# A change to a kernel

A Trainium2 kernel in raw Bass. Each change is traced through the code before it is run; then its result is given, and at the end why.

## The inputs

The reference program's inputs, by name, type and shape:

~~~text
L0_attn_x: float32 [2, 2048, 256]
L0_attn_Wq1: float32 [256, 256]
L0_attn_Wq2: float32 [256, 256]
L0_attn_Wk1: float32 [256, 256]
L0_attn_Wk2: float32 [256, 256]
L0_attn_Wv: float32 [256, 512]
L0_attn_Wo: float32 [512, 256]
L0_attn_lq1: float32 [16, 16]
L0_attn_lk1: float32 [16, 16]
L0_attn_lq2: float32 [16, 16]
L0_attn_lk2: float32 [16, 16]
L0_ffn_w1_w: float32 [1024, 256]
L0_ffn_w1_s: float32 [1024]
L0_ffn_w2_w: float32 [1024, 256]
L0_ffn_w2_s: float32 [1024]
L0_ffn_h1_w: float32 [1024, 1024]
L0_ffn_h1_s: float32 [1024]
L0_ffn_h2_w: float32 [1024, 1024]
L0_ffn_h2_s: float32 [1024]
L0_ffn_w3_w: float32 [256, 1024]
L0_ffn_w3_s: float32 [256]
~~~

## The kernel

This version passes the check below. Parts that the changes do not touch are left out, as marked.

~~~python
import math
from contextlib import ExitStack
import concourse.bass as bass
from concourse import mybir
F32 = mybir.dt.float32
F32R = mybir.dt.float32r
BF16 = mybir.dt.bfloat16
I32 = mybir.dt.int32
ACT = mybir.ActivationFunctionType
ALU = mybir.AluOpType
AXIS = mybir.AxisListType
BATCH, SEQ, EMBED = 2, 2048, 256
HEADS, HEAD_DIM = 16, 16
VALUE_DIM = 2 * HEAD_DIM
HIDDEN = 1024
TOKENS = BATCH * SEQ
PARTS = 128
TILE = 512
SUBS = TILE // PARTS
TILES = TOKENS // TILE
BLOCKS = TOKENS // PARTS
EC = EMBED // PARTS
HC = HIDDEN // PARTS
VC = HEADS * VALUE_DIM // PARTS
KEY_BLOCKS = SEQ // PARTS
QUERY_TILES = SEQ // TILE
# ... lines 27 to 31 left out
SCORE_ROWS = 3 * HEAD_DIM
SHIFT_ROWS = 2
STACK_ROWS = SCORE_ROWS + SHIFT_ROWS
HALF_ROWS = 64
ONES_ROW = 32
KINDS = ("q1", "q2", "k1", "k2")
CHUNK = HIDDEN
FFN_CHUNKS = {"w1t": (0, 2), "w2t": (2, 4), "h1t": (4, 12), "h2t": (12, 20), "w3t": (20, 22)}
CHUNKS = 22
EARLY_CHUNKS = 7
LAYERS = 2 * HC
# ... lines 43 to 48 left out
def layer_kernel(nc, x, xt, wqk, wv, wo, lq1, lk1, lq2, lk2, ffn, scales, s3, out):
    qk_raw = nc.dram_tensor("qk_raw", (2, EMBED, 2, TOKENS), F32, kind="Internal").ap()
# ... lines 51 to 53 left out
    diffs = nc.dram_tensor("diffs", (BLOCKS, PARTS, HEADS, VALUE_DIM), F32, kind="Internal").ap()
    with ExitStack() as ctx:
        def sb(name, shape, dt=F32):
            return ctx.enter_context(nc.sbuf_tensor(name, shape, dt))
        keep = dict(
            scales=sb("scales", [PARTS, 4, HC]), counts=sb("counts", [PARTS, 2 * CHUNKS]), wide_col=sb("wide_col", [PARTS, 2]),
            s3=sb("s3", [PARTS, EMBED]),
            ident=sb("ident", [PARTS, PARTS]), neg_lam=sb("neg_lam", [PARTS, HEADS]),
            bound=sb("bound", [PARTS, 2]), exact=sb("exact", [PARTS, 1], I32), wide=sb("wide", [PARTS, 1], I32),
            low_rows=sb("low_rows", [PARTS, 2]), shift_row=sb("shift_row", [PARTS, 1]), safe_row=sb("safe_row", [PARTS, 1]),
# ... lines 64 to 68 left out
        sems, finish_credits = finish_sems(finish)
        max_sems, max_credits = maximum_sems(finish)
        attn_sems, attn_credits = attention_sems(finish)
        with nc.sbuf_tensor("ffn_f", [PARTS, CHUNKS, CHUNK], F32) as whole_w:
# ... lines 73 to 126 left out
class Room:
# ... lines 128 to 133 left out
    def sb(self, name, shape, dt=F32):
        return self.ctx.enter_context(self.nc.sbuf_tensor(f"{self.phase}_{name}", shape, dt))
    def twins(self, name, shape):
        with self.nc.sbuf_tensor(f"{self.phase}_{name}_raw", shape, F32) as raw:
# ... lines 138 to 148 left out
def project_programs(nc, sem_room, keep, rounded, heads, xt_in, wqk_in, wv_in, lam_in, ffn, ffn_s, qk_raw, values, shift, ones, later_credits):
    scales, s3 = ffn_s
    M_TILES = len(KINDS) * EC
    BANKS = 4
# ... lines 153 to 155 left out
    LAST = TILES - 1
# ... lines 157 to 160 left out
        v_sb = [room.sb(f"v{u}", [PARTS, HEADS, SUBS, VALUE_DIM]) for u in range(2)]
# ... lines 162 to 177 left out
        ident = keep["ident"]
# ... lines 179 to 199 left out
        exp_done = sem_room.sem("exp_done")
# ... lines 201 to 395 left out
                        nc.vector.scalar_tensor_tensor(keep["neg_lam"][:, :], lam_exp[:, 1, :], -LAM_INIT, lam_exp[:, 0, :], ALU.add, ALU.subtract).then_inc(lam_done, 1)
# ... lines 397 to 473 left out
PIECE = TILE
# ... lines 475 to 487 left out
    heads = dict(
        q_raw=[], q=[], k_raw=[], k=[], v=[],
        spare=room.sb("spare", [PARTS, 2, PIECE], F32R),
    )
# ... lines 492 to 496 left out
        raw, stack = room.twins(f"{name}{u}", [PARTS, TOKENS])
# ... lines 498 to 504 left out
MAX_CHUNKS = [(qb, s, c) for qb in range(KEY_BLOCKS) for s in range(2) for c in range(qb // SUBS + 1)]
MAX_BANKS = 4
MAX_CUTS = 3
MAX_STORES = 2 * 16
def maximum_sems(room):
    sems = {name: room.sem(f"max_{name}") for name in
            ("const_done", "loaded", "halved", "scored", "bank_free", "reduced", "row_ready", "transposed", "cut", "stored", "first_loaded", "maximised")}
    credits = [(sems["bank_free"], MAX_BANKS), (sems["scored"], 1), (sems["cut"], MAX_CUTS), (sems["stored"], MAX_STORES), (sems["transposed"], 1)]
    return sems, credits
def maximum_programs(nc, keep, sems, heads, qk_raw, shift, ones, values_copied):
    CHUNKS = MAX_CHUNKS
    NCH = len(CHUNKS)
    BANKS = MAX_BANKS
# ... lines 518 to 522 left out
    const_done, loaded, halved, scored, bank_free, reduced, row_ready, transposed, cut, stored, first_loaded, maximised = (
        sems[name] for name in ("const_done", "loaded", "halved", "scored", "bank_free", "reduced", "row_ready", "transposed", "cut", "stored", "first_loaded", "maximised"))
# ... lines 525 to 575 left out
                    nc.tensor.transpose(t_ps[:, :], row_max[:, :], keep["ident"][:, :]).then_inc(transposed, 1)
# ... lines 577 to 608 left out
PROBS = 4
# ... lines 610 to 612 left out
def split_buffers(nc):
    with Room(nc, "split") as room:
        early = early_buffers(room)
        split = finish_buffers(room, early)
# ... lines 617 to 621 left out
def early_buffers(room):
    def split(name, shape):
        return [room.sb(f"{name}{k}", shape, F32R) for k in range(2)]
    early = dict(normed_t=split("normed_t", [PARTS, VC * PARTS]), heads=room.sb("heads", [PARTS, SUBS, HEADS * VALUE_DIM]),
# ... lines 626 to 629 left out
        early[name] = room.sb(name, [PARTS, SUBS * HEADS])
    early["norm"] = norm_buffers(room, "mid")
    return early
def norm_buffers(room, which):
    return dict(
        stats=room.sb(f"{which}_stats", [PARTS, SUBS, 6]), mean_var=room.sb(f"{which}_mean_var", [PARTS, SUBS, 2]),
        var=room.sb(f"{which}_var", [PARTS, SUBS]), root=room.sb(f"{which}_root", [PARTS, SUBS]),
        quotient=room.sb(f"{which}_quotient", [PARTS, SUBS]), rstd=room.sb(f"{which}_rstd", [PARTS, SUBS]),
# ... lines 638 to 651 stand in the diff
    PAIR_AT = (2, 6, 7, 10)
    STEPS = []
    for t in range(QUERY_TILES):
# ... lines 655 to 657 left out
        STEPS += [(t, blocks) for blocks in order]
    END = [max(k for k, (t, _) in enumerate(STEPS) if t == tile) for tile in range(QUERY_TILES)]
    UNITS = []
    for k, (t, blocks) in enumerate(STEPS):
        UNITS += [(k, [0, 1])] if blocks[0] == SUBS * t + SUBS // 2 else [(k, [0]), (k, [1])]
# ... lines 663 to 669 stand in the diff
    SLOTS = 3
# ... lines 671 to 676 stand in the diff
        t, blocks = STEPS[k]
        offs = [max(0, j - SUBS * t) * PARTS for j in blocks]
        place = TILE - sum(TILE - off for off in offs)
        places = []
        for j, off in zip(blocks, offs):
            places.append((j, off, TILE - off, place))
            place += TILE - off
        return places
    CORNERS = [[place for j, _, _, place in laid(k) if j >= SUBS * STEPS[k][0]] for k in range(len(STEPS))]
    with Room(nc, "attn") as room:
        q_sb, k_sb, v_sb, spare = (heads[name] for name in ("q", "k", "v", "spare"))
# ... lines 688 to 710 stand in the diff
        KNOWN = LAST * D
        WIDE_AT = END[1] + 2
        EARLY = {END[1] + 4: [("turn", 0)], END[1] + 7: [("project", 0)], END[1] + 8: [("turn", 1)], END[1] + 10: [("project", 1)],
# ... lines 714 to 720 stand in the diff
        PIECE_ORDER = [(0, 0), (0, 1), (1, 0), (1, 1), (0, 2), (1, 2), (0, 3), (1, 3)]
        CUT_ORDER = [(name, b * QUERY_TILES + t) for b, t in PIECE_ORDER for name in ("k", "q")]
        CUTS_UP_TO = [2 * (max(n for n, (_, tile) in enumerate(PIECE_ORDER) if tile <= t) + 1) for t in range(QUERY_TILES)]
        BATCH_BEGINS = [2 * min(n for n, (batch, _) in enumerate(PIECE_ORDER) if batch == b) for b in range(BATCH)]
        CUTS = len(CUT_ORDER)
        HALVES = 2 * (CHUNKS - EARLY_CHUNKS)
# ... lines 727 to 732 left out
        def if_wide(eng, wide, name, late, late_all, load):
            with eng.If(wide == 0):
                finish[0][name](eng, late)
            with eng.If(wide != 0):
                late_all()
                eng.drain()
                eng.sem_inc(wide_begun, 1)
                eng.wait_ge(wide_begun, ENGINES)
                load()
                finish[1][name](eng, None)
        def no_part():
            return None
        def load_wide(eng):
# ... lines 746 to 761 stand in the diff
                        sp.wait_ge(compared, n)
                    k, cols = half_chunk(n)
                    sp.dma_start(stage, ffn[k, :, cols]).then_inc(w_loaded, 16)
            def load_whole():
                for k in range(CHUNKS):
                    sp.dma_start(whole_w[:, k, :], ffn[k]).then_inc(wide_loaded, 16)
                sp.wait_ge(wide_loaded, 16 * CHUNKS)
            def late():
                store_rest(LAST)
                sp.wait_ge(stored, STORES + STORES * HEADS)
            def head(h, u, r, first, last):
                if last:
                    sp.wait_ge(probs_free, PROBS + NS * h)
                    sp.dma_start(early["mid"][:, :, :], x.rearrange("b (t s p) e -> (b t) p s e", s=SUBS, p=PARTS)[0]).then_inc(x_in, 16)
                    sp.dma_start(early["wo_raw"][:, :, :], wo.rearrange("(c p) n -> p c n", p=PARTS)).then_inc(wo_in, 16)
# ... lines 777 to 782 stand in the diff
                    load_shift(sp.dma_start, q_raw[1 - u], shift, stacks_loaded[1 - u][0], h + 1, slice(0, TOKENS))
                    for b in range(BATCH):
                        load_stacks(sp.dma_start, q_raw[1 - u], k_raw[1 - u], qk_raw, ones, stacks_loaded[1 - u][b], h + 1, STACK_ROWS, slice(b * SEQ, (b + 1) * SEQ))
                    sp.wait_ge(probs_free, PROBS + NS * h)
                    sp.dma_start(v_sb[1 - u][:, :, :], values[h + 1]).then_inc(values_loaded[1 - u], 16)
# ... lines 788 to 794 stand in the diff
            sp.wait_ge(stored, STORES + STORES * LAST)
            wide = load_wide(sp)
            sp.wait_ge(probs_free, PROBS + NS * HEADS)
            if_wide(sp, wide, "sync", late, late, load_whole)
            sp.wait_ge(out_stored, OUT_STORED)
        def gpsimd_program(pool):
            for h in range(HEADS):
                for k in range(NS):
                    if not CORNERS[k]:
                        continue
                    pool.wait_ge(exp_done, NU * h + LAST_UNIT[k] + 1)
                    pool.sem_inc(mask_begun, 1)
                    for place in CORNERS[k]:
# ... lines 808 to 813 stand in the diff
            if_wide(pool, load_wide(pool), "gpsimd", None, no_part, no_part)
        def scalar_program(act):
            for h in range(HEADS):
                for n, (k, batches) in enumerate(UNITS):
                    start = laid(k)[0][3]
                    width = TILE - start
# ... lines 820 to 826 left out
        def tensor_program(pe, exact):
            def turn_ident(times):
                for _ in range(times):
                    nc.tensor.transpose(sums_ps[1][:, 0:PARTS], keep["ident"][:, :], keep["ident"][:, :])
            def scores(h, u, r, first, n):
                k, batches = UNITS[n]
                t, blocks = STEPS[k]
# ... lines 834 to 850 left out
                for i, b in enumerate(batches):
                    for j, off, width, place in laid(k):
                        col = i * (TILE - start) + place - start
                        for s in range(2):
                            rows = slice(s * HALF_ROWS, s * HALF_ROWS + STACK_ROWS)
                            last = nc.tensor.matmul(s_ps[(NU * h + n) % SLOTS][:, s, col:col + width],
# ... lines 857 to 859 left out
            def weigh(h, u, k):
                t, blocks = STEPS[k]
                sums = sums_ps[t % 2]
                if h == 0 and k == 0:
                    pe.wait_ge(*begun["v0_copied"])
                pe.wait_ge(exp_done, NU * h + LAST_UNIT[k] + 1)
                if CORNERS[k]:
                    pe.wait_ge(masked, MASKS[-1] * h + MASKS[k])
                if blocks[0] == 0:
                    pe.wait_ge(sums_bank_free, NT * h + t + 1)
# ... lines 870 to 886 stand in the diff
                    pe.wait_ge(sums_bank_free, NT * LAST + (2 + 2 if s == 0 else 2 + 3))
                else:
                    pe.wait_ge(early_added, s)
                for c in range(VC):
                    last = nc.tensor.transpose(sums_ps[1 - s // 2][:, c * PARTS:(c + 1) * PARTS], early["heads"][:, s, c * PARTS:(c + 1) * PARTS], keep["ident"][:, :])
                last.then_inc(early_turned, 1)
            def project(s):
# ... lines 894 to 896 left out
                for c in range(VC):
                    for i, (a, b) in enumerate(EARLY_PASSES):
                        last = nc.tensor.matmul(sums_ps[1 - s // 2][:, 0:EMBED], early["normed_t"][a][:, c * PARTS:(c + 1) * PARTS], early["wo"][b][:, c, :],
                                                start=(c == 0 and i == 0), stop=(c == VC - 1 and i == len(EARLY_PASSES) - 1))
                last.then_inc(early_projected, 1)
            def turn_mid(c):
# ... lines 903 to 905 left out
                else:
                    pe.wait_ge(exp_done, NU * HEADS - SLOTS + 1)
                for s in range(SUBS):
                    last = nc.tensor.transpose(MID_BANKS[c][:, s * PARTS:(s + 1) * PARTS], early["mid"][:, s, c * PARTS:(c + 1) * PARTS], keep["ident"][:, :])
                last.then_inc(early_turned, 1)
            def use(h, u, first, k):
                if k < 0:
                    if first:
# ... lines 914 to 923 stand in the diff
            def head(h, u, r, first, last):
                for k in range(NS):
                    for n, (step, _) in enumerate(UNITS):
                        if step == k:
                            scores(h, u, r, first, n)
                    use(h, u, first, k - LAG)
                if last:
                    for k in range(NS - LAG, NS - 1):
                        use(h, u, first, k)
            if exact:
                pe.wait_ge(maximised, 1)
# ... lines 935 to 943 stand in the diff
                    rows = slice(s * HALF_ROWS + ONES_ROW, (s + 1) * HALF_ROWS)
                    both = q_sb[0][rows, :].rearrange("p (b n) -> p b n", b=BATCH)[:, :, bass.ts(t, TILE)]
                    nc.vector.tensor_scalar(both, both.bitcast(F32), keep["shift_add"][rows, 0:1], None, ALU.add).then_inc(shift_added, 1)
            def finish_query_rows():
                nc.vector.scalar_tensor_tensor(keep["query_rows"][:, :], keep["safe_row"][:, :], -1.0, keep["shift_add"][:, :], ALU.mult, ALU.add).then_inc(shift_ready, 1)
                dve.wait_ge(shift_ready, 1)
                nc.vector.tensor_tensor(keep["query_rows"][:, :], keep["query_rows"][:, :], keep["low_rows"][:, 0:1], ALU.add).then_inc(shift_ready, 1)
# ... lines 951 to 960 left out
            def round_half(n):
# ... lines 962 to 965 left out
                nc.vector.scalar_tensor_tensor(stage, rounded[:, k, cols].bitcast(F32), 1.0, stage, ALU.mult, ALU.not_equal,
                                               accum_out=keep["counts"][:, EARLY_CHUNKS + n:EARLY_CHUNKS + n + 1]).then_inc(compared, 1)
            def sum_counts():
                dve.wait_ge(compared, HALVES)
                nc.vector.tensor_reduce(keep["wide_col"][:, 0:1], keep["counts"][:, 0:EARLY_CHUNKS + HALVES], AXIS.X, ALU.add).then_inc(wide_ready, 1)
# ... lines 971 to 1002 stand in the diff
                nc.vector.tensor_scalar(rows[:, :, D - 1], total[:, :], -1.0, None, ALU.mult).then_inc(vec, 1)
# ... lines 1004 to 1023 stand in the diff
                nc.vector.tensor_copy(early["wo"][0][:, :, :], early["wo_raw"][:, :, :]).then_inc(early_wo_high, 1)
                dve.wait_ge(early_wo_high, 1)
                nc.vector.tensor_tensor(early["wo"][1][:, :, :], early["wo_raw"][:, :, :], early["wo"][0][:, :, :].bitcast(F32), ALU.subtract).then_inc(early_wo_low, 1)
            def inverse_root(var, root, quotient, rstd, steps, first):
                nc.vector.tensor_scalar(root[:, :].bitcast(I32), var[:, :].bitcast(I32), 0.5, ROOT_BITS, ALU.mult, ALU.add).then_inc(steps, 1)
                for i in range(ROOT_STEPS):
                    dve.wait_ge(steps, first + 3 * i + 1)
                    nc.vector.reciprocal(quotient[:, :], root[:, :]).then_inc(steps, 1)
                    dve.wait_ge(steps, first + 3 * i + 2)
                    nc.vector.tensor_tensor(quotient[:, :], quotient[:, :], var[:, :], ALU.mult).then_inc(steps, 1)
                    dve.wait_ge(steps, first + 3 * i + 3)
                    nc.vector.scalar_tensor_tensor(root[:, :], quotient[:, :], 4.0 ** i, root[:, :], ALU.mult, ALU.add).then_inc(steps, 1)
                dve.wait_ge(steps, first + 3 * ROOT_STEPS + 1)
                nc.vector.reciprocal(rstd[:, :], root[:, :]).then_inc(steps, 1)
                dve.wait_ge(steps, first + 3 * ROOT_STEPS + 2)
            def early_rstd():
# ... lines 1040 to 1046 stand in the diff
                nc.vector.scalar_tensor_tensor(rows, rows, 2.0 ** ROOT_STEPS * (1.0 - LAM_INIT), rstd, ALU.mult, ALU.mult).then_inc(early_normed, 1)
            def early_split(n, high, low):
                bank = sums_ps[1 - n // 2][:, :] if n < SUBS else MID_BANKS[n - SUBS]
# ... lines 1050 to 1070 left out
            def early_mid_norm():
# ... lines 1072 to 1077 left out
                for s in range(SUBS):
                    nc.vector.tensor_scalar(early["mid"][:, s, :], early["mid"][:, s, :], bufs["mean_var"][:, s, 0:1], bufs["rstd"][:, s:s + 1],
                                            ALU.subtract, ALU.mult).then_inc(early_mid_ready, 1)
            def early_xt(c):
                early_split(SUBS + c, early["xt"][0][:, c, :], early["xt"][1][:, c, :])
# ... lines 1083 to 1104 stand in the diff
                set_wide()
                early_heads(3)
                early_add(3)
                early_mid_stats()
# ... lines 1109 to 1123 stand in the diff
                    begun["wait_placed"](dve, TILES - 1, name)
                    cut_piece(nc, dve, heads[f"{name}_raw"][0][:, bass.ts(TILES - 1, TILE)], heads[name][0][:, bass.ts(TILES - 1, TILE)], spare[:, 0, :],
# ... lines 1126 to 1130 left out
            add_shift(0)
            add_shift(1)
# ... lines 1133 to 1139 stand in the diff
                cut_stacks(h + 1, 1 - h % 2, range(CUTS // 2, CUTS))
                if 2 * h < HALVES:
                    round_half(2 * h)
                tile(h, 3)
# ... lines 1144 to 1150 stand in the diff
    heads_loaded = room.sem("heads_loaded")
    x_loaded = [room.sem(f"x_loaded{u}") for u in range(2)]
# ... lines 1153 to 1165 left out
        vec=room.sem(f"{which}_vec"), aggr_begun=room.sem(f"{which}_aggr_begun"), var_ready=room.sem(f"{which}_var_ready"),
# ... lines 1167 to 1182 left out
    stored = room.sem("stored")
    credits = [(summed, 2), (xt_ready, EC), (gelu_done, LAYERS), (hid_low, LAYERS), (y_free, 2 * SUBS), (stored, 16)]
# ... lines 1185 to 1187 left out
def finish_buffers(room, early):
    split = early is not None
    D = VALUE_DIM
    HALF = SUBS // 2
# ... lines 1192 to 1196 left out
        bufs["heads"] = room.sb("heads", [PARTS, SUBS, HEADS * D])
    bufs["square"] = [room.sb(f"square{n}", [PARTS, HEADS, D]) for n in range(2)]
    bufs["head_var"] = room.sb("head_var", [PARTS, SUBS * HEADS])
# ... lines 1200 to 1215 left out
def finish_programs(nc, keep, sems, bufs, split, weights, attn_sems, x, wo, diffs, out):
# ... lines 1217 to 1219 left out
    D = VALUE_DIM
    HALF = SUBS // 2
# ... lines 1222 to 1227 left out
    diffs_stored, diffs_ahead, early_low = attn_sems["stored"], attn_sems["ahead_stored"], attn_sems["early_low"]
# ... lines 1229 to 1232 left out
     gated_high, gated_low, hid_projected, gelu_done, hid_high, hid_low, y_projected, y_free, stored) = sems
# ... lines 1234 to 1236 left out
    LAST = TILES - 1
# ... lines 1238 to 1269 left out
        def tile(t, u, r, prior, more):
            if more:
                sp.wait_ge(normed_turned, SUBS * t + SUBS)
                load_heads(t + 1)
            if split and not prior:
                late()
            if prior:
                if more:
                    sp.wait_ge(y_added, SUBS * t)
                    load_x(t + 1, 1 - u)
                store(t - 1)
# ... lines 1281 to 1294 left out
        def tile(t, u, r, prior, more):
            if more:
                squares(t + 1)
        all_tiles(pool, lambda: None, tile, lambda: None)
    def tensor_program(pe, late):
        ident = keep["ident"]
        def turn_heads(n, s):
# ... lines 1302 to 1306 left out
            for c in range(VC):
                last = nc.tensor.transpose(turn_ps[s % 2][:, c * PARTS:(c + 1) * PARTS], heads_sb[:, s, c * PARTS:(c + 1) * PARTS], ident[:, :])
            last.then_inc(normed_turned, 1)
        def project(n, s):
# ... lines 1311 to 1313 left out
            for c in range(VC):
                for k, (a, b) in enumerate(PASSES):
                    last = nc.tensor.matmul(y_ps[s // HALF][:, s % HALF, :], normed_t[a][:, c * PARTS:(c + 1) * PARTS], wo_p[b][:, c, :],
                                            start=(c == 0 and k == 0), stop=(c == VC - 1 and k == len(PASSES) - 1))
            last.then_inc(projected, 1)
        def turn_mid(n, u):
            pe.wait_ge(norm_sems["mid"]["ready"], SUBS * n + SUBS)
            for c in range(EC):
                for s in range(SUBS):
                    last = nc.tensor.transpose(turn_ps[c][:, s * PARTS:(s + 1) * PARTS], mid[u][:, s, c * PARTS:(c + 1) * PARTS], ident[:, :])
                last.then_inc(mid_turned, 1)
        def begin():
# ... lines 1326 to 1338 left out
                   (1, 0): [(project, 1), (turn_heads, 3)], (1, 1): [(project, 2)], (1, 2): [(project, 3)]}
        def tile(t, u, r, prior, more):
# ... lines 1341 to 1348 stand in the diff
                    pe.wait_ge(gated, HC * t + m - 1)
                for w, bank in zip(("w1t", "w2t"), pair):
                    for c in range(EC):
                        for k in range(CUTS):
                            last = nc.tensor.matmul(bank[:, :], weights[w][:, c, m * PARTS:(m + 1) * PARTS], xt[k][:, c, :],
                                                    start=(c == 0 and k == 0), stop=(c == EC - 1 and k == CUTS - 1))
                last.then_inc(up_projected, 1)
            for layer, (w, hid, ready, first) in enumerate([("h1t", hid_a, gated_ready, HC * t), ("h2t", hid_b, hid_ready, LAYERS * t + LAYERS)]):
                for m in range(HC):
                    n = layer * HC + m
                    if n < 4:
                        pe.wait_ge(gated, HC * t + HC - 1 + n // 2)
                    else:
                        pe.wait_ge(gelu_done, LAYERS * t + LAYERS + n - 3)
                    for c in range(HC):
                        if m == 0:
                            pe.wait_ge(ready, first + c + 1)
                        for k in range(CUTS):
                            last = nc.tensor.matmul(hid_ps[m % 4][:, :], weights[w][:, c, m * PARTS:(m + 1) * PARTS], hid[k][:, c, :],
                                                    start=(c == 0 and k == 0), stop=(c == HC - 1 and k == CUTS - 1))
                    last.then_inc(hid_projected, 1)
                    if more:
                        for step, s in BETWEEN.get((layer, m), []):
                            step(t + 1, s)
                        if (layer, m) == (1, 6):
                            turn_mid(t + 1, 1 - u)
            for s, chunks in [(0, range(HC - 1)), (1, range(HC - 1)), (0, [HC - 1]), (1, [HC - 1]), (2, range(HC)), (3, range(HC))]:
                if 0 in chunks:
                    pe.wait_ge(y_free, SUBS * t + 2 * SUBS + max(0, s - 1))
                for c in chunks:
                    if s == 0:
                        pe.wait_ge(hid_ready, LAYERS * t + LAYERS + HC + c + 1)
                    for k in range(CUTS):
                        last = nc.tensor.matmul(y_ps[s % 2][:, s // 2, :], hid_a[k][:, c, s * PARTS:(s + 1) * PARTS], weights["w3t"][:, c, :],
                                                start=(c == 0 and k == 0), stop=(c == HC - 1 and k == CUTS - 1))
                if HC - 1 in chunks:
                    last.then_inc(y_projected, 1)
# ... lines 1386 to 1423 left out
        def tile(t, u, r, prior, more):
            for m in range(HC + 1):
                n = HC * t + m
                if m < HC:
                    act.wait_ge(up_projected, n + 1)
                    if m >= 2:
                        act.wait_ge(gated, n - 1)
                    nc.scalar.activation(gate[m % 2][:, :], hid_ps[2 * (m % 2)][:, :], ACT.Silu, scale=keep["s1"][:, m:m + 1]).then_inc(gate_ready, 1)
                if m > 0 and split:
                    act.wait_ge(gated, n)
                    nc.scalar.copy(hid_a[0][:, m - 1, :], whole[(m - 1) % 2][:, :]).then_inc(gated_high, 1)
            for layer, (hid, s) in enumerate([(hid_b, "hs1"), (hid_a, "hs2")]):
                for m in range(HC):
                    n = layer * HC + m
                    act.wait_ge(hid_projected, LAYERS * t + n + 1)
                    if split:
                        if n < 2:
                            act.wait_ge(gated_low, HC * t + HC - 1 + n)
                        else:
                            act.wait_ge(hid_low, LAYERS * t + LAYERS + n - 1)
                    gelu = whole[m % 2][:, :] if split else hid[0][:, m, :]
                    nc.scalar.activation(gelu, hid_ps[m % 4][:, :], ACT.Gelu, scale=keep[s][:, m:m + 1]).then_inc(gelu_done, 1)
                    if split:
                        act.wait_ge(gelu_done, LAYERS * t + LAYERS + n + 1)
                        nc.scalar.copy(hid[0][:, m, :], whole[m % 2][:, :]).then_inc(hid_high, 1)
                    if (layer, m) == (0, 2):
                        if more:
                            head_root_of(t + 1)
                        if prior:
                            norm_root_of("y", t - 1)
                    if more:
                        if (layer, m) in BETWEEN:
                            copy_heads(t + 1, BETWEEN[layer, m])
                        if (layer, m) == (1, 4):
                            norm_root_of("mid", t + 1)
            if more:
                high_xt(t + 1)
        all_tiles(act, begin, tile, last_roots)
    def vector_program(dve, late):
# ... lines 1463 to 1492 left out
            dve.wait_ge(sems["vec"], v0 + SUBS)
# ... lines 1494 to 1496 left out
            dve.wait_ge(sems["vec"], v0 + 2 * SUBS)
# ... lines 1498 to 1503 left out
            nc.vector.reciprocal(quotient[:, :], root[:, :]).then_inc(sems["vec"], 1)
            dve.wait_ge(sems["vec"], v0 + 1)
            nc.vector.tensor_tensor(quotient[:, :], quotient[:, :], bufs["var"][:, :], ALU.mult).then_inc(sems["vec"], 1)
            dve.wait_ge(sems["vec"], v0 + 2)
            nc.vector.tensor_tensor(quotient[:, :], quotient[:, :], root[:, :], ALU.add).then_inc(sems["vec"], 1)
            dve.wait_ge(sems["vec"], v0 + 3)
            nc.vector.tensor_scalar(quotient[:, :], quotient[:, :], 0.5, None, ALU.mult).then_inc(sems["vec"], 1)
            dve.wait_ge(sems["vec"], v0 + 4)
            nc.vector.reciprocal(bufs["rstd"][:, :], quotient[:, :]).then_inc(sems["vec"], 1)
            dve.wait_ge(sems["vec"], v0 + 5)
# ... lines 1514 to 1539 left out
            dve.wait_ge(sems["vec"], v0 + HALF)
            for s in range(HALF * half, HALF * (half + 1)):
                nc.vector.bn_aggr(bufs["mean_var"][:, s, :], bufs["stats"][:, s, :]).then_inc(sems["vec"], 1)
            dve.wait_ge(sems["vec"], v0 + 2 * HALF)
# ... lines 1544 to 1550 left out
            nc.vector.reciprocal(quotient[:, cols], root[:, cols]).then_inc(sems["vec"], 1)
            dve.wait_ge(sems["vec"], v0 + 1)
            nc.vector.tensor_tensor(quotient[:, cols], quotient[:, cols], bufs["var"][:, cols], ALU.mult).then_inc(sems["vec"], 1)
            dve.wait_ge(sems["vec"], v0 + 2)
            nc.vector.tensor_tensor(quotient[:, cols], quotient[:, cols], root[:, cols], ALU.add).then_inc(sems["vec"], 1)
            dve.wait_ge(sems["vec"], v0 + 3)
            nc.vector.tensor_scalar(quotient[:, cols], quotient[:, cols], 0.5, None, ALU.mult).then_inc(sems["vec"], 1)
            dve.wait_ge(sems["vec"], v0 + 4)
            nc.vector.reciprocal(bufs["rstd"][:, cols], quotient[:, cols]).then_inc(sems["vec"], 1)
            dve.wait_ge(sems["vec"], v0 + 5)
# ... lines 1561 to 1563 left out
        def begin():
# ... lines 1565 to 1567 left out
                                   (mid_sems["vec"], 2 * SUBS + 5), (mid_sems["aggr_begun"], 1), (mid_sems["var_ready"], 1), (mid_sems["ready"], SUBS)])
# ... lines 1569 to 1573 left out
            mid_stats(0, 0)
            norm_apply("mid", 0, mid[0])
# ... lines 1576 to 1583 stand in the diff
                        if m < 2:
                            dve.wait_ge(hid_low, LAYERS * t + LAYERS)
# ... lines 1586 to 1588 left out
                    nc.vector.scalar_tensor_tensor(product, hid_ps[2 * (m % 2) + 1][:, :], keep["s2"][:, m:m + 1], gate[m % 2][:, :],
                                                   ALU.mult, ALU.mult).then_inc(gated, 1)
                if m > 0 and split:
                    dve.wait_ge(gated_high, n)
# ... lines 1593 to 1599 stand in the diff
                        dve.wait_ge(diffs_ahead, DIFFS_AHEAD)
                        dve.wait_ge(diffs_stored, DIFFS_STORED)
# ... lines 1602 to 1630 left out
        def end():
# ... lines 1632 to 1634 left out
    return dict(sync=sync_program, gpsimd=gpsimd_program, tensor=tensor_program, scalar=scalar_program, vector=vector_program,
                stored=(stored, 16 + 16 * (TILES + 1)))
# ... lines 1637 to 1645 left out
        turned = rows_first(np.asarray(inputs[f"L0_ffn_{name}_w"]).T).reshape(PARTS, -1, CHUNK)
# ... lines 1647 to 1669 left out
~~~

## The check

Each version is built for the chip and then run in the instruction-level simulator with its race detector on. The run must end, and the outputs must be finite and agree with the reference within bounds. A version can fail by a data race, a semaphore race, a deadlock, NaN or inf, wrong values, a read of memory that it has not written, or a refusal by the build. The simulator fills memory that was never written with NaN and refuses most reads of bytes that still belong to an earlier tile.

## Change 1, to the kernel above

~~~diff
--- before.py
+++ after.py
@@ -638,14 +638,14 @@
     )
 def attention_sems(room):
     sems = {name: room.sem(f"attn_{name}") for name in
-            ("scored", "exp_done", "mask_begun", "masked", "probs_free", "sums_copied", "turned", "sums_bank_free", "vec", "diff_ready", "stored",
+            ("scored", "exp_done", "mask_begun", "masked", "probs_free", "sums_bank_free", "vec", "diff_ready", "stored",
              "shift_ready", "shift_added", "cut_high", "cut_done", "w_loaded", "w_rounded", "compared", "wide_ready", "wide_reduced",
-             "head_squared", "head_summed", "x_in", "wo_in", "heads_in", "heads_whole", "early_wo_high", "early_wo_low", "early_var_ready",
+             "known_squared", "known_summed", "last_squared", "last_summed", "first_stored", "x_in", "wo_in", "heads_in", "heads_whole", "early_wo_high", "early_wo_low", "early_var_ready",
              "early_vec", "early_normed", "early_turned", "early_high", "early_low", "early_projected", "early_added", "early_mid_vec", "early_mid_var_ready",
              "early_mid_ready", "wide_set", "wide_begun", "wide_loaded", "ahead_stored")}
     sems["values_loaded"] = [room.sem(f"attn_values_loaded{u}") for u in range(2)]
     sems["stacks_loaded"] = [[room.sem(f"attn_stacks_loaded{u}{b}") for b in range(BATCH)] for u in range(2)]
-    credits = [(sems["probs_free"], PROBS), (sems["sums_bank_free"], 2), (sems["turned"], 1), (sems["stored"], 16 * BATCH)]
+    credits = [(sems["probs_free"], PROBS), (sems["sums_bank_free"], 2), (sems["known_summed"], 1), (sems["stored"], 16 * BATCH)]
     return sems, credits
 def attention_programs(nc, begun, maximised, keep, sems, heads, early, qk_raw, shift, ones, values, ffn, rounded, whole_w, x, wo, diffs, finish):
     SINGLE_AT = (1, 1, 1, 11)
@@ -663,7 +663,6 @@
     NU = len(UNITS)
     LAST_UNIT = [max(n for n, (step, _) in enumerate(UNITS) if step == k) for k in range(len(STEPS))]
     LAG = 3
-    TURN_LAG = 2
     MASKS = [sum(j >= SUBS * t for t, blocks in STEPS[:k + 1] for j in blocks) for k in range(len(STEPS))]
     NS = len(STEPS)
     NT = QUERY_TILES
@@ -671,6 +670,9 @@
     FILLED_UNITS = 4
     FILL_TURNS = 3
     D = VALUE_DIM
+    HALF_TILE = TILE // 2
+    GROUPS = TILE // (2 * D)
+    ROWS = BATCH * D
     VEC = 5
     LAST = HEADS - 1
     def laid(k):
@@ -688,23 +690,23 @@
         q_raw, k_raw = heads["q_raw"], heads["k_raw"]
         stage = spare[:, 1, :].bitcast(F32)
         probs = [room.sb(f"probs{n}", [PARTS, BATCH, 2, TILE]) for n in range(PROBS)]
-        sums_sb = room.sb("sums_sb", [PARTS, TILE])
-        raw = room.sb("raw", [PARTS, SUBS * BATCH, 2, D])
-        recip = room.sb("recip", [PARTS, SUBS * BATCH, 2])
-        total = room.sb("total", [PARTS, SUBS * BATCH])
-        diff = room.sb("diff", [PARTS, KEY_BLOCKS * BATCH, D])
+        raw = room.sb("raw", [PARTS, 2, GROUPS, D])
+        recip = room.sb("recip", [PARTS, 2, GROUPS])
+        total = room.sb("total", [PARTS, GROUPS])
+        diff = room.sb("diff", [PARTS, NT * GROUPS, D])
         head_square = room.sb("head_square", [PARTS, SUBS, D])
+        known_square = room.sb("known_square", [PARTS, LAST, D])
         head_var = room.sb("head_var", [PARTS, SUBS * HEADS])
         s_ps = [room.ps(f"s_ps{n}", [PARTS, 2, TILE]) for n in range(SLOTS)]
         sums_ps = [room.ps(f"sums_ps{n}", [PARTS, TILE]) for n in range(2)]
-        (scored, exp_done, mask_begun, masked, probs_free, sums_copied, turned, sums_bank_free, vec, diff_ready, stored,
+        (scored, exp_done, mask_begun, masked, probs_free, sums_bank_free, vec, diff_ready, stored,
          shift_ready, shift_added, cut_high, cut_done, w_loaded, w_rounded, compared, wide_ready, wide_reduced, stacks_loaded, values_loaded) = (sems[name] for name in (
-             "scored", "exp_done", "mask_begun", "masked", "probs_free", "sums_copied", "turned", "sums_bank_free", "vec", "diff_ready", "stored",
+             "scored", "exp_done", "mask_begun", "masked", "probs_free", "sums_bank_free", "vec", "diff_ready", "stored",
              "shift_ready", "shift_added", "cut_high", "cut_done", "w_loaded", "w_rounded", "compared", "wide_ready", "wide_reduced",
              "stacks_loaded", "values_loaded"))
-        (head_squared, head_summed, x_in, wo_in, heads_in, heads_whole, early_wo_high, early_wo_low, early_var_ready, early_vec, early_normed,
+        (known_squared, known_summed, last_squared, last_summed, first_stored, x_in, wo_in, heads_in, heads_whole, early_wo_high, early_wo_low, early_var_ready, early_vec, early_normed,
          early_turned, early_high, early_low, early_projected, early_added, early_mid_vec, early_mid_var_ready, early_mid_ready, wide_set, wide_begun, wide_loaded) = (sems[name] for name in (
-             "head_squared", "head_summed", "x_in", "wo_in", "heads_in", "heads_whole", "early_wo_high", "early_wo_low", "early_var_ready", "early_vec", "early_normed",
+             "known_squared", "known_summed", "last_squared", "last_summed", "first_stored", "x_in", "wo_in", "heads_in", "heads_whole", "early_wo_high", "early_wo_low", "early_var_ready", "early_vec", "early_normed",
              "early_turned", "early_high", "early_low", "early_projected", "early_added", "early_mid_vec", "early_mid_var_ready", "early_mid_ready", "wide_set", "wide_begun", "wide_loaded"))
         ahead_stored = sems["ahead_stored"]
         STORES = 16 * BATCH
@@ -714,7 +716,8 @@
                  END[2] + 3: [("turn", 2)], END[2] + 5: [("project", 2)], END[2] + 6: [("turn", 3)], END[2] + 8: [("project", 3)],
                  END[2] + 12: [("mid", 0), ("mid", 1)]}
         MID_BANKS = [sums_ps[0][:, :], s_ps[(NU * HEADS - SLOTS) % SLOTS][:, 0, :]]
-        LAST_ROWS = SUBS * (NT - 1)
+        LAST_GROUPS = GROUPS * (NT - 1)
+        SQUARES_AT = (3, 5, 7, 9)
         ENGINES = 5
         out_stored, OUT_STORED = finish[0]["stored"]
         TAIL = 2
@@ -746,16 +749,20 @@
             eng.wait_ge(wide_set, 1)
             return eng.value_load(keep["wide"][0:1, 0:1])
         def sync_program(sp):
-            def store_rows(h, rows, done):
+            def store_rows(h, b, begin, end, done):
+                to = diffs[b * KEY_BLOCKS:(b + 1) * KEY_BLOCKS, :, h, :].rearrange("k (g p) n -> p (k g) n", p=ROWS)
+                sp.dma_start(to[:, begin:end, :], diff[b * ROWS:(b + 1) * ROWS, begin:end, :]).then_inc(done, 16)
+            def store_first(h):
+                sp.wait_ge(diff_ready, NT * h + 1)
+                store_rows(h, 0, 0, GROUPS, first_stored)
+            def store_ahead(h, last):
+                sp.wait_ge(diff_ready, NT * h + NT - 1)
                 for b in range(BATCH):
-                    sp.dma_start(diffs[b * KEY_BLOCKS + rows.start:b * KEY_BLOCKS + rows.stop, :, h, :].rearrange("k p n -> p k n"),
-                                 diff[:, :, :].rearrange("p (k b) n -> p k b n", b=BATCH)[:, rows, b, :]).then_inc(done, 16)
-            def store_ahead(h):
-                sp.wait_ge(diff_ready, NT * h + NT - 1)
-                store_rows(h, slice(0, LAST_ROWS), ahead_stored)
+                    store_rows(h, b, GROUPS if last and b == 0 else 0, LAST_GROUPS, ahead_stored)
             def store_rest(h):
                 sp.wait_ge(diff_ready, NT * h + NT)
-                store_rows(h, slice(LAST_ROWS, KEY_BLOCKS), stored)
+                for b in range(BATCH):
+                    store_rows(h, b, LAST_GROUPS, NT * GROUPS, stored)
             def load_half(n):
                 if n < HALVES:
                     if n > 0:
@@ -777,6 +784,9 @@
                     store_rest(h - 1)
                     sp.wait_ge(ahead_stored, STORES * LAST)
                     sp.dma_start(early["heads"][:, :, 0:KNOWN], diffs[0:SUBS].rearrange("s p h d -> p s (h d)")[:, :, 0:KNOWN]).then_inc(heads_in, 16)
+                    store_first(h)
+                    sp.wait_ge(first_stored, 16)
+                    sp.dma_start(early["heads"][:, :, KNOWN:KNOWN + D], diffs[0:SUBS].rearrange("s p h d -> p s (h d)")[:, :, KNOWN:KNOWN + D]).then_inc(heads_whole, 16)
                 else:
                     if not first:
                         sp.wait_ge(scored, NU * h)
@@ -788,7 +798,7 @@
                     if not first:
                         store_rest(h - 1)
                 load_half(2 * h)
-                store_ahead(h)
+                store_ahead(h, last)
                 load_half(2 * h + 1)
             all_heads(head)
             sp.wait_ge(ahead_stored, STORES * HEADS)
@@ -808,6 +818,13 @@
                         corner = probs[k % PROBS][:, :, :, place:place + PARTS].rearrange("p b s n -> p (b s) n")
                         pool.affine_select(out=corner, in_=corner, compare_op=ALU.is_ge, fill=0.0, base=0,
                                            pattern=[[0, 2 * BATCH], [1, PARTS]], channel_multiplier=-1).then_inc(masked, 1)
+                    if h == LAST and k in SQUARES_AT:
+                        s = SQUARES_AT.index(k)
+                        if s == 0:
+                            pool.wait_ge(heads_in, 16)
+                        pool.wait_ge(known_summed, s + 1)
+                        known = early["heads"][:, s, 0:KNOWN].rearrange("p (h d) -> p h d", d=D)
+                        pool.tensor_tensor(known_square[:, :, :], known, known, ALU.mult).then_inc(known_squared, 1)
                     if h == LAST and k == WIDE_AT:
                         pool.wait_ge(wide_ready, 1)
                         pool.partition_all_reduce(keep["wide_col"][:, 1:2], keep["wide_col"][:, 0:1], PARTS, bass.bass_isa.ReduceOp.max).then_inc(wide_reduced, 1)
@@ -870,17 +887,14 @@
                     if h == LAST and t == NT - 1:
                         pe.wait_ge(early_added, SUBS // 2)
                 for j, off, width, place in laid(k):
-                    for b in range(BATCH):
-                        for s in range(2):
-                            c = 2 * b + s
-                            last = nc.tensor.matmul(sums[c * D:(c + 1) * D, off:TILE], v_sb[u][:, b * KEY_BLOCKS + j, :], probs[k % PROBS][:, b, s, place:place + width],
-                                                    start=(j == 0), stop=(k == END[t] and j == blocks[-1]))
+                    for s in range(2):
+                        for b in range(BATCH):
+                            alternate = probs[k % PROBS][:, b, s, place:place + width].rearrange("p (g r n) -> p g r n", r=2, n=D)
+                            for r in range(2):
+                                c = 2 * b + r
+                                last = nc.tensor.matmul(sums[c * D:(c + 1) * D, s * HALF_TILE + off // 2:(s + 1) * HALF_TILE], v_sb[u][:, b * KEY_BLOCKS + j, :],
+                                                        alternate[:, :, r, :], start=(j == 0 and s == 0), stop=(k == END[t] and j == blocks[-1] and s == 1))
                 last.then_inc(probs_free, 1)
-            def turn(h, t):
-                pe.wait_ge(sums_copied, NT * h + t + 1)
-                for i in range(SUBS):
-                    last = nc.tensor.transpose(sums_ps[t % 2][:, i * PARTS:(i + 1) * PARTS], sums_sb[:, i * PARTS:(i + 1) * PARTS], keep["ident"][:, :])
-                last.then_inc(turned, 1)
             def turn_heads(s):
                 pe.wait_ge(early_normed, s + 1)
                 if s in (0, SUBS // 2):
@@ -914,10 +928,6 @@
                         return
                     h, u, k = h - 1, 1 - u, k + NS
                 weigh(h, u, k)
-                if k - TURN_LAG in END:
-                    turn(h, END.index(k - TURN_LAG))
-                elif k - TURN_LAG + NS in END and not first:
-                    turn(h - 1, END.index(k - TURN_LAG + NS))
                 if h == LAST:
                     for what, n in EARLY.get(k, []):
                         {"turn": turn_heads, "project": project, "mid": turn_mid}[what](n)
@@ -935,9 +945,7 @@
             all_heads(head)
             wide = load_wide(pe)
             use(LAST, LAST % 2, False, NS - 1)
-            def late():
-                turn(LAST, NT - 1)
-            if_wide(pe, wide, "tensor", late, late, lambda: pe.wait_ge(wide_loaded, 16 * CHUNKS))
+            if_wide(pe, wide, "tensor", None, no_part, lambda: pe.wait_ge(wide_loaded, 16 * CHUNKS))
         def vector_program(dve, exact):
             def add_shift(t):
                 for s in range(2):
@@ -971,32 +979,26 @@
             def set_wide():
                 dve.wait_ge(wide_reduced, 1)
                 nc.vector.tensor_scalar(keep["wide"][:, :], keep["wide_col"][:, 1:2], 0.0, None, ALU.is_gt).then_inc(wide_set, 1)
-            def copy_sums(h, t):
-                n = NT * h + t
+            def take_sums(h, t):
                 dve.wait_ge(probs_free, PROBS + NS * h + END[t] + 1)
-                dve.wait_ge(turned, n + 1)
-                nc.vector.tensor_copy(sums_sb[:, :], sums_ps[t % 2][:, :]).then_inc(sums_copied, 1)
-            def take_turned(h, t):
-                n = NT * h + t
-                dve.wait_ge(turned, n + 2)
-                nc.vector.tensor_copy(raw[:, :, :, :].rearrange("p k s d -> p (k s d)"), sums_ps[t % 2][:, :]).then_inc(sums_bank_free, 1)
+                nc.vector.transpose(raw[:, :, :, :].rearrange("p s g d -> p (s g d)"), sums_ps[t % 2][:, :]).then_inc(sums_bank_free, 1)
             def finish_tile(h, t):
                 n = NT * h + t
                 v0 = VEC * n
-                rows = diff[:, SUBS * BATCH * t:SUBS * BATCH * (t + 1), :]
-                sums = raw[:, :, :, :].rearrange("p k s d -> p (k s) d")
+                rows = diff[:, GROUPS * t:GROUPS * (t + 1), :]
+                sums = raw[:, :, :, :].rearrange("p s g d -> p (s g) d")
                 dve.wait_ge(sums_bank_free, 2 + n + 1)
                 nc.vector.reciprocal(recip[:, :, :], raw[:, :, :, D - 1]).then_inc(vec, 1)
                 dve.wait_ge(vec, v0 + 1)
                 nc.vector.tensor_tensor(sums[:, :, 0:D - 1], sums[:, :, 0:D - 1],
-                                        recip[:, :, :].rearrange("p k s -> p (k s)").unsqueeze(2).to_broadcast([PARTS, 2 * SUBS * BATCH, D - 1]), ALU.mult).then_inc(vec, 1)
+                                        recip[:, :, :].rearrange("p s g -> p (s g)").unsqueeze(2).to_broadcast([PARTS, 2 * GROUPS, D - 1]), ALU.mult).then_inc(vec, 1)
                 dve.wait_ge(vec, v0 + 2)
                 if t < NT - 1:
                     if h > 0:
                         dve.wait_ge(ahead_stored, STORES * h)
                 else:
                     dve.wait_ge(stored, STORES * h + STORES)
-                nc.vector.scalar_tensor_tensor(rows[:, :, 0:D - 1], raw[:, :, 1, 0:D - 1], keep["neg_lam"][:, bass.ts(h, 1)], raw[:, :, 0, 0:D - 1], ALU.mult, ALU.add).then_inc(vec, 1)
+                nc.vector.scalar_tensor_tensor(rows[:, :, 0:D - 1], raw[:, 1, :, 0:D - 1], keep["neg_lam"][:, bass.ts(h, 1)], raw[:, 0, :, 0:D - 1], ALU.mult, ALU.add).then_inc(vec, 1)
                 dve.wait_ge(vec, v0 + 3)
                 nc.vector.tensor_reduce(total[:, :], rows[:, :, 0:D - 1], AXIS.X, ALU.add).then_inc(vec, 1)
                 dve.wait_ge(vec, v0 + 4)
@@ -1004,20 +1006,19 @@
                 dve.wait_ge(vec, v0 + 5)
                 dve.sem_inc(diff_ready, 1)
             def tile(h, t):
-                copy_sums(h, t)
-                take_turned(h, t)
+                take_sums(h, t)
                 finish_tile(h, t)
-            def early_rows():
-                return diff[:, 0:SUBS * BATCH:BATCH, :]
-            def square_heads(h):
-                if h > 0:
-                    dve.wait_ge(head_summed, h)
-                nc.vector.tensor_tensor(head_square[:, :, :], early_rows(), early_rows(), ALU.mult).then_inc(head_squared, 1)
-                dve.wait_ge(head_squared, h + 1)
-                nc.vector.tensor_reduce(head_var[:, :].rearrange("p (s h) -> p s h", h=HEADS)[:, :, h], head_square[:, :, :], AXIS.X, ALU.add).then_inc(head_summed, 1)
+            def sum_known(s):
+                dve.wait_ge(known_squared, s + 1)
+                nc.vector.tensor_reduce(head_var[:, :].rearrange("p (s h) -> p s h", h=HEADS)[:, s, 0:LAST], known_square[:, :, :], AXIS.X, ALU.add).then_inc(known_summed, 1)
             def early_var():
-                nc.vector.tensor_copy(early["heads"][:, :, KNOWN:KNOWN + D], early_rows()).then_inc(heads_whole, 1)
-                dve.wait_ge(head_summed, HEADS)
+                dve.wait_ge(heads_whole, 16)
+                newest = early["heads"][:, :, KNOWN:KNOWN + D]
+                nc.vector.tensor_tensor(head_square[:, :, :], newest, newest, ALU.mult).then_inc(last_squared, 1)
+                dve.wait_ge(last_squared, 1)
+                nc.vector.tensor_reduce(head_var[:, :].rearrange("p (s h) -> p s h", h=HEADS)[:, :, LAST], head_square[:, :, :], AXIS.X, ALU.add).then_inc(last_summed, 1)
+                dve.wait_ge(known_summed, 1 + SUBS)
+                dve.wait_ge(last_summed, 1)
                 nc.vector.tensor_scalar(head_var[:, :], head_var[:, :], 1.0 / D, LN_EPS, ALU.mult, ALU.add).then_inc(early_var_ready, 1)
             def early_wo():
                 dve.wait_ge(wo_in, 16)
@@ -1040,7 +1041,6 @@
                 dve.wait_ge(early_var_ready, 1)
                 inverse_root(head_var, early["head_root"], early["head_quotient"], early["head_rstd"], early_vec, 0)
                 dve.wait_ge(heads_in, 16)
-                dve.wait_ge(heads_whole, 1)
             def early_norm(s):
                 rows = early["heads"][:, s, :].rearrange("p (h d) -> p h d", d=D)
                 rstd = early["head_rstd"][:, s * HEADS:(s + 1) * HEADS].unsqueeze(2).to_broadcast([PARTS, HEADS, D])
@@ -1083,22 +1083,20 @@
             def last_head(h):
                 sum_counts()
                 tile(h, 0)
-                square_heads(h)
+                early_wo()
+                for s in range(SUBS):
+                    sum_known(s)
                 early_var()
-                early_wo()
-                copy_sums(h, 1)
                 early_rstd()
                 early_norm(0)
                 early_norm(1)
-                take_turned(h, 1)
-                finish_tile(h, 1)
+                tile(h, 1)
                 early_norm(2)
                 early_norm(3)
                 for s in range(2):
                     early_heads(s)
                     early_add(s)
-                copy_sums(h, 2)
-                take_turned(h, 2)
+                take_sums(h, 2)
                 early_heads(2)
                 finish_tile(h, 2)
                 early_add(2)
@@ -1109,15 +1107,9 @@
                 early_mid_norm()
                 early_xt(0)
                 early_xt(1)
-                copy_sums(h, 3)
-            def late(part):
-                if part == 0:
-                    take_turned(LAST, NT - 1)
-                else:
-                    finish_tile(LAST, NT - 1)
-            def late_all():
-                late(0)
-                late(1)
+                take_sums(h, NT - 1)
+            def late():
+                finish_tile(LAST, NT - 1)
             def rest_of_first():
                 add_shift(2)
                 for i, name in enumerate(("q", "k")):
@@ -1133,7 +1125,6 @@
             rest_of_first()
             for h in range(LAST):
                 tile(h, 0)
-                square_heads(h)
                 tile(h, 1)
                 cut_stacks(h + 1, 1 - h % 2, range(0, CUTS // 2))
                 tile(h, 2)
@@ -1144,7 +1135,7 @@
                 if 2 * h + 1 < HALVES:
                     round_half(2 * h + 1)
             last_head(LAST)
-            if_wide(dve, load_wide(dve), "vector", late, late_all, no_part)
+            if_wide(dve, load_wide(dve), "vector", late, late, no_part)
     return dict(sync=sync_program, gpsimd=gpsimd_program, tensor=tensor_program, scalar=scalar_program, vector=vector_program)
 def finish_sems(room):
     wo_loaded = room.sem("wo_loaded")
@@ -1341,8 +1332,6 @@
             pe.wait_ge(xt_ready, EC * t + 2 * EC)
             for m in range(HC):
                 pair = hid_ps[2 * (m % 2):2 * (m % 2) + 2]
-                if split and not prior and m == 2:
-                    late()
                 if m < 2:
                     pe.wait_ge(gelu_done, LAYERS * t + LAYERS - 2 + 2 * m)
                 else:
@@ -1576,8 +1565,6 @@
         def tile(t, u, r, prior, more):
             for m in range(HC + 1):
                 n = HC * t + m
-                if split and not prior and m == 2:
-                    late(0)
                 if m < HC:
                     dve.wait_ge(gate_ready, n + 1)
                     if split:
@@ -1593,7 +1580,7 @@
                     nc.vector.tensor_tensor(hid_a[1][:, m - 1, :], whole[(m - 1) % 2][:, :], hid_a[0][:, m - 1, :].bitcast(F32),
                                             ALU.subtract).then_inc(gated_low, 1)
             if split and not prior:
-                late(1)
+                late()
             for layer, hid in enumerate((hid_b, hid_a)):
                 for m in range(HC):
                     if split and not prior and (layer, m) == (0, 5):
~~~

### Trace

**Step 1. Hunks in order.**
- `attention_sems`: removes `sums_copied`, `turned`, `head_squared`, `head_summed`. Adds `known_squared`, `known_summed` (credit 1), `last_squared`, `last_summed`, `first_stored`.
- Constants: `TURN_LAG` goes. HALF_TILE=256, GROUPS=8, ROWS=64 arrive.
- - Buffers: `sums_sb` goes, `raw` and `recip` are reshaped, `total` and `diff` keep their shapes, now written with GROUPS, and `known_square` is added.
- `LAST_GROUPS`=24 and `SQUARES_AT = (3, 5, 7, 9)`.
- sync: `store_rows` is rewritten. `store_first` and a second load into `early["heads"]` are new.
- gpsimd: squares of the known heads inside the mask loop.
- tensor: `weigh` takes alternate 32-query groups. `turn` and its late call go.
- vector: `take_sums` is a direct DVE transpose. `sum_known` and a new `early_var` arrive, `last_head` is reordered, and `late` is reduced.
- finish: the `late` calls at m == 2 go, and one call stays after the gate loop.

**Step 2. The new matmul layout.** D=32 and c=2b+r, so the outputs start at partitions 0, 32, 64, 96, one quadrant each. For j=0 the width is 512 and `alternate` is [128, 8, 2, 32]. Each r picks 256 elements, matching columns `s*256 : (s+1)*256`. For off=384 the width is 128, which gives g=2, 64 elements and columns 192:256 of the half. Counts agree.

**Step 3. Does `start=(j == 0 and s == 0)` leave half of the bank stale?** Per the Trainium skill's PSUM page, a first_mm clears the bits of the whole 2 KiB bank on the quadrants it writes. With s=0 the bits of columns 256:512 are cleared too, so the s=1 matmul of j=0 overwrites there. Later j accumulate. For c=1 the region is another quadrant with its own s=0 start. The suspicion closes on `for s` being outermost and s=0 coming first.

**Step 4. The transpose.** The input at partition 32c+d, column (8s+g)*32+n goes to partition 32c+n, column (8s+g)*32+d, as the Vector page's independent 32×32 blocks give. So `raw[64b+32r+n, s, g, d]` holds query 64g+32r+n. The denominator sits at d=D-1, as `raw[:, :, :, D - 1]` reads it. `raw[:, 1]` and `raw[:, 0]` are the two score maps. The input is fp32 PSUM, and VectorE may read it. Right values.

**Step 5. The store.** `"k (g p) n -> p (k g) n"` with p=64 gives 32 groups, and group 2k+g begins at token 64(2k+g). `diff` index 8t+g begins at token 512t+64g. These agree. The partitions are b*64 to b*64+64. Each ahead store is two DMAs, 32 = STORES, also in the last head, where b=0 starts at GROUPS. `first_stored` carries the remaining part.

**Step 6. Bank release.** `take_sums` waits for `probs_free >= PROBS + NS*h + END[t] + 1` and increments `sums_bank_free` once. Tile n on PE waits for n+1, which is 2 credits plus the release of tile n-2. In order. `raw` is rewritten only after `vec` reached v0+5. Turn 0 in the last head waits for NT*LAST+4, the release of tile 1, which is bank 1.

**Step 7. The newest head's load.** sync waits for `diff_ready >= NT*h + 1`. `tile(h, 0)` gives that before `early_var` waits for `heads_whole` 16. `finish_tile(15, 0)` needs `ahead_stored >= 32*15`, issued by sync at the end of head 14. No cycle among these.

**Step 8. The gpsimd squares: at which k do they run?** The loop reads

`for k in range(NS):`
`if not CORNERS[k]: continue`
`pool.wait_ge(exp_done, ...)`

and the new block `if h == LAST and k in SQUARES_AT:` stands after it, in the same body. So it runs only where `CORNERS[k]` is non-empty. The lines that build `order` are left out, so the layout has to be bounded from printed facts.
- A step holds at most 512 columns: `place = TILE - sum(...)`.
- Tile 0 has blocks 0..3 of widths 512, 384, 256, 128, a total of 1280, so three steps at the least. PAIR_AT[0]=2 and SINGLE_AT[0]=1 fit [0], [2], [1,3], and the name pair fits 384+128. Then k = 0, 1, 2 and END[0]=2.
- Tile 1 has blocks 0..7. Blocks 0..3 are 512 wide each, so each stands alone and has no corner, because corners need j >= 4. Blocks 4, 6 and the pair 5,7 make three corner steps. That is seven steps, k=3..9.
- With SINGLE_AT=1 and PAIR_AT=6: k=3 [0], k=4 [6], k=5 [1], k=6 [2], k=7 [3], k=8 [4], k=9 [5,7].
- Tile 2 follows: k=10 [0], k=11 [10]. WIDE_AT = END[1]+2 = 11 lands on a corner step, as the existing use of the same loop needs.

**Step 9. Does the conclusion hang on the hidden ordering?** Block 0 is the one with `start`, so it must come first in its tile; otherwise the start would clear earlier sums. k=3 is therefore block 0 of tile 1, with `CORNERS[3] == []`. Only three of the steps 3..9 have corners, so four squares cannot all run there under any order. A four-step tile 0 would contradict the pair position 2 and the pairing that `laid` handles.

**Step 10. Follow it.** In head 15 the pool skips k=3, 5 and 7, so s=0, 1 and 2 are never squared. At k=9 it masks its corners, then s=3: `pool.wait_ge(known_summed, 4)`. `known_summed` holds its credit, 1. Its only other increments are in `sum_known` on DVE. DVE, after `tile(15, 0)` and `early_wo()`, stands at `sum_known(0)`: `dve.wait_ge(known_squared, 1)`. The only increment of `known_squared` is the skipped pool instruction, or the one behind the pool's own wait. Each waits for the other.

Nobody else frees them. PE soon needs masks of k=11 that the pool never reaches, and sync waits for a `diff_ready` of 63 that DVE never gives.

**Step 11. Remaining places.** `known_square` has its WAR guarded by `known_summed`. `early_norm` in place would follow all four `known_squared` waits. The finish phase's removed `late(0)` took its `turned` wait with it, and no wait on `turned` or `sums_copied` remains in the printed text. SBUF: `known_square` adds 1920 bytes and `sums_sb` returns 2048. No refusal is evident: `tensor_tensor` on the pool is SBUF only.

**Step 12. Weighing.** The layout change, the stores and the bank releases close. The pool's `continue` ahead of the squares makes DVE and pool wait for each other in head 15 on every schedule. No race or wrong value was found that would be met earlier. The forecast is a hang.

Verdict before the run: it deadlocks (chance of passing: 4 in 100).

### Result

The version deadlocked.

~~~text
DeadlockException: Deadlock detected!
simulate(): machine quiescent with 47 timeline(s) still parked — deadlock:
  core 0 I-16642: parked on SemWait { wait: SyncWait { sync_type: semaphore, id: 156, ant_name: Some("finish_attn_masked"), wait_mode: sem_ge_imm, wait_value: Some(249), wait_reg: None }, receive_overhead_ns: 29 }
  core 0 I-1755: parked on SemWait { wait: SyncWait { sync_type: semaphore, id: 172, ant_name: Some("finish_attn_known_summed"), wait_mode: sem_ge_imm, wait_value: Some(4), wait_reg: None }, receive_overhead_ns: 35 }
[cut]
~~~

## Trying a fix

Steps 8 to 10 found it. The pool is parked on `known_summed` 4, square s=3 at k=9; the other wait, `masked` 249 = 16 * 15 + 9, is PE's at k=11. The message is cut before DVE's wait. The squares must run ahead of the corner `continue`.

~~~diff
--- before.py
+++ after.py
@@ -811,4 +811,11 @@
             for h in range(HEADS):
                 for k in range(NS):
+                    if h == LAST and k in SQUARES_AT:
+                        s = SQUARES_AT.index(k)
+                        if s == 0:
+                            pool.wait_ge(heads_in, 16)
+                        pool.wait_ge(known_summed, s + 1)
+                        known = early["heads"][:, s, 0:KNOWN].rearrange("p (h d) -> p h d", d=D)
+                        pool.tensor_tensor(known_square[:, :, :], known, known, ALU.mult).then_inc(known_squared, 1)
                     if not CORNERS[k]:
                         continue
@@ -819,11 +826,4 @@
                         pool.affine_select(out=corner, in_=corner, compare_op=ALU.is_ge, fill=0.0, base=0,
                                            pattern=[[0, 2 * BATCH], [1, PARTS]], channel_multiplier=-1).then_inc(masked, 1)
-                    if h == LAST and k in SQUARES_AT:
-                        s = SQUARES_AT.index(k)
-                        if s == 0:
-                            pool.wait_ge(heads_in, 16)
-                        pool.wait_ge(known_summed, s + 1)
-                        known = early["heads"][:, s, 0:KNOWN].rearrange("p (h d) -> p h d", d=D)
-                        pool.tensor_tensor(known_square[:, :, :], known, known, ALU.mult).then_inc(known_squared, 1)
                     if h == LAST and k == WIDE_AT:
                         pool.wait_ge(wide_ready, 1)
~~~

All four squares now run, each ahead of its step's masks. At k=3 the pool waits for head 14's results only; at k=5 it waits for tile 0 and `sum_known(0)`, which need no mask past k=2; k=7 and k=9 wait on DVE alone. No new cycle shows. The risk is a fault that the hang hid, in the early phase of head 15 or where the finish phase lost its `late` calls, since those waits are partly left out. Chance of passing: 77 in 100.

The patched version passed the check.

The run confirms that the four squares and sums complete; the patched version was not run on a chip. The patch cures the fault. In return, head 15's masks at k=9 come behind a square that waits for `sum_known(2)`. "The squares must run ahead of the corner `continue`" is too strong: indices of four corner steps would also reach the block. "k=11" and "no mask past k=2" rest on the left-out `order` lines.

## Why change 1 failed

The rule comes from the code: a wait needs an increment that is actually issued, so code below a `continue` counts only for the trips that reach it. Before the change DVE issued both the squares and the sums of every head in `square_heads`, outside the pool's corner loop, so no skipped step could withhold one. The cycle is in the program's own semaphores, so a chip would hang too (not run there).

The trace in hindsight. The forecast was right. Steps 8 to 10 decided it. Step 8's layout, such as "k=8 [4]", and step 9's three-step tile 0 rest on the left-out `order` lines; the failing run shows a corner at k=9, where the pool is parked, but not the places of tile 1's other corner steps. The patched version keeps the transpose layout, stores and bank releases that steps 2 to 7 closed, and its pass shows no second fault behind the hang that the check can find.

To carry over. When work with semaphore increments is added to a loop body below a `continue`, list the trips that reach it and count its increments against every wait, above all when the trips are named by hard-coded indices.
